# A change to a kernel

A Trainium2 kernel in Tile for eight cores. Each change is traced through the code before it is run; then its result is given, and at the end why.

## The inputs

From the reference program:

~~~python
kernel_name = 'mk_perceiver_d1_seqx_r4_b5b664'
~~~

The reference program's inputs, by name, type and shape, before any split over the cores:

~~~text
x: bfloat16 [64, 64, 256]
ctx_768: bfloat16 [64, 256, 192]
L0_xattn_Wq: bfloat16 [256, 512]
L0_xattn_Wk: bfloat16 [192, 512]
L0_xattn_Wv: bfloat16 [192, 512]
L0_xattn_Wo: bfloat16 [512, 256]
L0_xattn_bo: bfloat16 [256]
L0_attn_Wq: bfloat16 [256, 256]
L0_attn_bq: bfloat16 [256]
L0_attn_Wk: bfloat16 [256, 256]
L0_attn_bk: bfloat16 [256]
L0_attn_Wv: bfloat16 [256, 256]
L0_attn_bv: bfloat16 [256]
L0_attn_Wo: bfloat16 [256, 256]
L0_attn_bo: bfloat16 [256]
L0_attn_rw: bfloat16 [16, 16, 64]
L0_ffn_router_w: bfloat16 [256, 8]
L0_ffn_w_in: bfloat16 [8, 256, 256]
L0_ffn_b_in: bfloat16 [8, 256]
L0_ffn_w_out: bfloat16 [8, 256, 256]
L0_ffn_b_out: bfloat16 [8, 256]
~~~

## The kernel

This version passes the check below. Parts that the changes do not touch are left out, as marked.

~~~python
import concourse.bass as bass
import concourse.tile as tile
from concourse import libnrt, mybir
F32 = mybir.dt.float32
BF16 = mybir.dt.bfloat16
ALU = mybir.AluOpType
ACTF = mybir.ActivationFunctionType
AX = mybir.AxisListType
ET = mybir.EngineType
_CORES = ("core_a", "core_b", "hbm")
NT = 4
BIG = -3.0e38
def input_shard_spec():
    return {"x": (_CORES, None, None), "ctx_768": (_CORES, None, None)}
ARRIVAL = {("ctx", 0): 2650, "wk": 4200, ("x", 0): 4100, "wv": 5200, "wq": 6000, ("ctx", 1): 6600, ("x", 1): 7000,
# ... lines 16 to 40 stand in the diff
            self.writers.setdefault(k, []).append(s)
        for d in s.deps:
# ... lines 43 to 91 stand in the diff
    out = outs[0]
    V, S, G, P, D = nc.vector, nc.scalar, nc.gpsimd, nc.tensor, nc.sync
    with (
        tc.sbuf_pool(name="const", bufs=1) as cst,
# ... lines 96 to 101 stand in the diff
            D.dma_start(out=bc[nm][:], in_=ins[nm][:].unsqueeze(0).to_broadcast([128, 256]))
        def load_lw(nm):
            lw[nm] = cst.tile([128, 2, 256], BF16, name="l" + nm)
            D.dma_start(out=lw[nm][:], in_=ins["L0_attn_" + nm][:, :].rearrange("(k p) e -> p k e", p=128))
        bc, lw = {}, {}
        ctx = cst.tile([128, 8, 2, 192], BF16, name="ctx")
        ctxv = ins["ctx_768"][:, :, :].rearrange("b (p u) c -> p b u c", u=2)
        x_sb = cst.tile([128, NT, 256], BF16, name="x_sb")
        xv = ins["x"][:, :, :].rearrange("(t b) i d -> (b i) t d", t=NT)
        wk_sb = cst.tile([128, 2, 512], BF16, name="wk_sb")
        wv_sb = cst.tile([128, 2, 512], BF16, name="wv_sb")
        wq_sb = cst.tile([128, 2, 512], BF16, name="wq_sb")
        D.dma_start(out=ctx[:, 0:2], in_=ctxv[:, 0:2])
        for ab in range(2):
            D.dma_start(out=wk_sb[:, ab, :], in_=ins["L0_xattn_Wk"][64 * ab : 64 * ab + 128, :])
        D.dma_start(out=x_sb[:, 0:2], in_=xv[:, 0:2])
        for ab in range(2):
            D.dma_start(out=wv_sb[:, ab, :], in_=ins["L0_xattn_Wv"][64 * ab : 64 * ab + 128, :])
        D.dma_start(out=wq_sb[:], in_=ins["L0_xattn_Wq"][:, :].rearrange("(k p) e -> p k e", p=128))
        D.dma_start(out=ctx[:, 2:4], in_=ctxv[:, 2:4])
        D.dma_start(out=x_sb[:, 2:4], in_=xv[:, 2:4])
        D.dma_start(out=ctx[:, 4:8], in_=ctxv[:, 4:8])
        bcast("L0_xattn_bo")
        wo_sb = cst.tile([128, 4, 256], BF16, name="wo_sb")
        D.dma_start(out=wo_sb[:], in_=ins["L0_xattn_Wo"][:, :].rearrange("(k p) e -> p k e", p=128))
        bcast("L0_attn_bo")
        rw_sb = cst.tile([128, 2, 64], BF16, name="rw_sb")
        D.dma_start(out=rw_sb[:], in_=ins["L0_attn_rw"][:, :, :].rearrange("(m h) d f -> (h d) m f", m=2))
        lb = cst.tile([128, 2, 2], BF16, name="lb")
        for i, nm in enumerate(("bq", "bk")):
# ... lines 132 to 137 left out
        rt_sb = cst.tile([128, 2, 8], BF16, name="rt_sb")
        D.dma_start(out=rt_sb[:], in_=ins["L0_ffn_router_w"][:, :].rearrange("(k p) e -> p k e", p=128))
        bout = cst.tile([8, 256], BF16, name="bout")
        D.dma_start(out=bout[:], in_=ins["L0_ffn_b_out"][:, :])
        win = cst.tile([128, 8, 2, 256], BF16, name="win")
        wout = cst.tile([128, 8, 2, 256], BF16, name="wout")
        bin_b = cst.tile([128, 8, 2], BF16, name="bin_b")
        for i in range(2):
            D.dma_start(out=win[:, 4 * i : 4 * i + 4], in_=ins["L0_ffn_w_in"][4 * i : 4 * i + 4, :, :].rearrange("e (k p) h -> p e k h", p=128))
            if i == 0:
                D.dma_start(out=bin_b[:], in_=ins["L0_ffn_b_in"][:, :].rearrange("e (m p) -> p e m", p=128), allow_slow_non_contiguous=True)
            D.dma_start(out=wout[:, 4 * i : 4 * i + 4], in_=ins["L0_ffn_w_out"][4 * i : 4 * i + 4, :, :].rearrange("e (k p) h -> p e k h", p=128))
        ident = cst.tile([128, 128], BF16, name="ident")
        v_sb = cst.tile([128, 16, 8, 65], BF16, name="v_sb")
        vext = [cst.tile([128, 16, 17], BF16, name=f"vext{t}") for t in range(NT)]
        kvbd = [cst.tile([128, 2, 8, 34], BF16, name=f"kvbd{t}") for t in range(NT)]
        tops = [cst.tile([128, 2, 8], F32, name=f"top{i}") for i in range(2)]
# ... lines 155 to 161 stand in the diff
        binf = cst.tile([128, 8, 2], F32, name="binf")
        ctxT = cst.tile([128, NT, 2, 512], BF16, name="ctxT")
        kT = cst.tile([128, NT, 4, 512], BF16, name="kT")
        xnT = kp_.tile([128, 2, 512], BF16, name="xnT")
        qT = kp_.tile([128, 4, 512], BF16, name="qT")
        xb = kp_.tile([128, NT, 256], F32, name="xb")
        x1 = kp_.tile([128, NT, 256], F32, name="x1")
        x1b = kp_.tile([128, NT, 256], F32, name="x1b")
        xn2T = kp_.tile([128, 2, 512], BF16, name="xn2T")
        rden = kp_.tile([128, NT, 8], F32, name="rden")
        x2 = kp_.tile([128, NT, 256], F32, name="x2")
        xn3T = kp_.tile([128, 2, 512], BF16, name="xn3T")
        gT = kp_.tile([8, 512], BF16, name="gT")
        osb = [kp_.tile([128, 256], BF16, name=f"osb{t}") for t in range(NT)]
        plan = Plan()
        dma = plan.at
        box = {}
        def tile_of(key, shape, dt=BF16, pool=None, tag=None, bufs=None):
            if key not in box:
                nm = "_".join(str(k) for k in key) if isinstance(key, tuple) else key
                box[key] = (pool or kp_).tile(shape, dt, name=nm, **({"tag": tag, "bufs": bufs} if tag else {}))
            return box[key]
        def claim(b):
            if b.t is None:
                b.t = ps.tile([128, 512 if b.dt is F32 else 1024], b.dt, tag=b.tag, name="bank_" + b.tag, bufs=Plan.BANKS[b.tag])
            return b.t
        def pe(dur, fn, r, w, alloc=(), free=(), chain=0.0, mode="full"):
            plan.add({"PE": (dur, fn)}, r, w, alloc, free, chain, mode)
        def act(cols, fn, r, w, free=(), chain=0.0):
            plan.add({"ACT": (55 + 0.835 * cols, fn)}, r, w, (), free, chain)
        def dve(dur, fn, r, w, free=(), chain=0.0):
            plan.add({"DVE": (dur, fn)}, r, w, (), free, chain)
        def pool(dur, fn, r, w, chain=0.0):
            plan.add({"POOL": (dur, fn)}, r, w, (), (), chain)
        def evac(cols, dst, src, r, w, free=(), chain=0.0, fast=False):
            plan.add({"ACT": (55 + 0.835 * cols, lambda: S.copy(dst(), src())),
# ... lines 198 to 211 stand in the diff
                V.memset(vext[t][:, :, 16:17], 1.0)
            for t in range(NT):
                V.memset(kvbd[t][:], 0.0)
# ... lines 215 to 226 stand in the diff
                    V.tensor_reduce(out=par[:, q : q + 1], in_=idv[:, q], axis=AX.XY, op=ALU.add)
# ... lines 228 to 237 stand in the diff
            def stats(i):
                st = tile_of((nm, "st", i), [128, 6], F32)
                V.bn_stats(out=st[:], in_=src(i))
                V.bn_aggr(out=mv()[:, i, :], in_=st[:])
            def apply(i):
# ... lines 243 to 249 stand in the diff
                 [(nm, "var")], [(nm, "rs")], chain=ch)
            for i in range(n):
                dve(256, lambda i=i: apply(i), [(nm, "rs")], [keys_out[i]], chain=ch)
        def turn(dst, src, key_in, key_out, ch):
            b = Bank(BF16)
            def go():
                for k in range(2):
                    P.transpose(claim(b)[:, k * 128 : k * 128 + 128], src()[:, k * 128 : k * 128 + 128], ident[:])
            pe(132, go, [key_in], [b], [b], chain=ch)
            evac(256, dst, lambda: b.t[:, 0:256].rearrange("p (k c) -> p k c", k=2), [b], [key_out], [b], ch, fast=True)
        def context(t, ch):
            b = Bank(BF16, group="ctx")
            def turns():
                for ab in range(2):
                    for u in range(4):
                        P.transpose(claim(b)[:, ab * 512 + u * 128 : ab * 512 + u * 128 + 128],
                                    ctx[:, 2 * t + u // 2, u % 2, ab * 64 : ab * 64 + 128], ident[:])
# ... lines 267 to 279 left out
            def values(g, be, bo, low):
                je, jo = slice(256 * g, 256 * g + 128), slice(256 * g + 128, 256 * g + 256)
                if low:
                    P.matmul(be.t[:], B()[64:128, je], wv_sb[64:128, 1, :], start=False, stop=True)
                    P.matmul(bo.t[:], A()[0:64, jo], wv_sb[0:64, 0, :], start=False, stop=True)
                else:
                    P.matmul(claim(be)[:], A()[:, je], wv_sb[:, 0, :], start=True, stop=False)
                    P.matmul(claim(bo)[:], B()[:, jo], wv_sb[:, 1, :], start=True, stop=False)
            for fn, wkey in ((keys, "wk"), (values, "wv")):
# ... lines 289 to 291 left out
                for g in range(2):
                    pe(263, lambda g=g, bks=bks, fn=fn: fn(g, *bks[g], True), [(bks[g][0], "hi")], bks[g], chain=ch, mode="rows2")
                    for i in range(2):
                        bk = bks[g][i]
                        if fn is keys:
                            evac(512, lambda g=g, i=i: kT[:, t, 2 * g + i, :], lambda bk=bk: bk.t[:], [bk], [("kT", t)], [bk], ch)
                        else:
                            evac(512, lambda g=g, i=i: v_sb[:, 4 * t + 2 * g + i, :, 0:64],
                                 lambda bk=bk: bk.t[:].rearrange("p (h d) -> p h d", h=8), [bk], [("v", t)], [bk], ch)
        def queries(hf, ch):
            hs = slice(256 * hf, 256 * hf + 256)
# ... lines 303 to 306 left out
            def project(g, b):
                for pr in range(2):
                    for k in range(2):
                        e0 = (2 * g + pr) * 128
                        P.matmul(claim(b)[:, pr * 256 : pr * 256 + 256], wq_sb[:, k, e0 : e0 + 128], xnT[:, k, hs], start=(k == 0), stop=(k == 1))
            for g in range(2):
                b = Bank()
                pe(524, lambda g=g, b=b: project(g, b), [("xnT", hf), "wq"], [b], [b], chain=ch)
                evac(512, lambda g=g: qT[:, 2 * g : 2 * g + 2, hs], lambda b=b: b.t[:].rearrange("p (r c) -> p r c", r=2), [b], [("qT", hf)], [b], ch)
            for i in range(2):
# ... lines 317 to 323 stand in the diff
                for u in range(2):
                    j0 = bb * 256 + u * 128
                    for pr in range(4):
                        for hh in range(2):
                            r = slice(hh * 64, hh * 64 + 64)
# ... lines 329 to 335 stand in the diff
                    act(512, lambda bb=bb, hh=hh, sp=sp: S.activation(P_(bb)[:, hh].rearrange("p u r i -> p (u r i)"), sp[hh].t[:], ACTF.Exp, scale=0.125),
                        [sp[hh]], [("p", t)], [sp[hh]], ch)
            o_sb = lambda: tile_of(("o", t), [128, 8, 64])
            def weighted(g, b):
                ov = claim(b)[:, 0:260].rearrange("p (h e) -> p h e", h=4)
                for h4 in range(4):
                    h = 4 * g + h4
                    for u in range(2):
                        for bb in range(2):
                            P.matmul(ov[bb * 64 : bb * 64 + 64, h4, :], P_(bb)[:, h % 2, u, h // 2, :],
                                     v_sb[:, 4 * t + 2 * bb + u, h, :], start=(u == 0), stop=(u == 1), skip_group_check=True)
            def normalise(g, b):
                ov = b.t[:, 0:260].rearrange("p (h e) -> p h e", h=4)
                rd = rden[:, t, 4 * g : 4 * g + 4]
                V.reciprocal(rd, ov[:, :, 64])
                V.tensor_tensor(out=o_sb()[:, 4 * g : 4 * g + 4, :], in0=ov[:, :, 0:64],
                                in1=rd.unsqueeze(2).to_broadcast([128, 4, 64]), op=ALU.mult)
# ... lines 353 to 359 stand in the diff
                for k in range(4):
                    P.transpose(claim(bt)[:, k * 128 : k * 128 + 128], o_sb()[:, 2 * k : 2 * k + 2, :].rearrange("p h d -> p (h d)"), ident[:])
            def project():
                for k in range(4):
                    P.matmul(claim(by)[:, 0:256], oT()[:, k, :], wo_sb[:, k, :], start=(k == 0), stop=(k == 3))
            pe(264, turns, [("o", t)], [bt], [bt], chain=ch)
            evac(512, lambda: oT()[:].rearrange("p k c -> p (k c)"), lambda: bt.t[:, 0:512], [bt], [("oT", t)], [bt], ch, fast=True)
            pe(524, project, [("oT", t), "wo"], [by], [by], chain=ch)
            dve(335, lambda: V.tensor_tensor(out=x1[:, t, :], in0=xb[:, t, :], in1=by.t[:, 0:256], op=ALU.add), [by, ("xb", t)], [("x1", t)], [by], ch)
# ... lines 369 to 374 stand in the diff
            qp = lambda: tile_of(("qp", t), [128, 2, 2, 2, 128])
            A_ = lambda nm: tile_of((nm, t), [128, 2, 128])
            def project(nm, b):
                for m in range(2):
                    for k in range(2):
                        P.matmul(claim(b)[:, m * 128 : m * 128 + 128], lw[nm][:, k, m * 128 : m * 128 + 128], xn2T[:, k, ts],
                                 start=(k == 0), stop=(k == 1))
            for i, nm in ((1, "Wk"), (0, "Wq")):
# ... lines 383 to 390 stand in the diff
                          "DVE": (598, lambda: V.tensor_scalar(out=dst(), in0=b.t[:], scalar1=0.0, scalar2=None, op0=ALU.max))},
                         [b], [w], (), [b], ch)
            def kfeat(kb):
                for m in range(2):
                    for g in range(2):
                        rs = slice(64 * g, 64 * g + 64)
                        P.matmul(claim(kb[g])[:, m * 256 : m * 256 + 256], A_("Wk")[rs, m, :], rwbd[rs, m, :], start=True, stop=True)
            def qfeat(qb):
                for m in range(2):
                    for pr in range(2):
                        for g in range(2):
                            rs = slice(64 * g, 64 * g + 64)
                            c0 = (m * 2 + pr) * 128
                            P.matmul(claim(qb[g])[:, c0 : c0 + 128], rwbd[rs, m, pr * 128 : pr * 128 + 128], A_("Wq")[rs, m, :], start=True, stop=True)
            def values(b):
                for k in range(2):
                    P.matmul(claim(b)[:, 0:256], xn2T[:, k, ts], lw["Wv"][:, k, :], start=(k == 0), stop=(k == 1))
            kb, qb, bv = [Bank(), Bank()], [Bank(), Bank()], Bank()
# ... lines 409 to 418 left out
            at = lambda pr: (pr // 4, (pr % 4) // 2, pr % 2)
            def kvsum(bk):
                for bb in range(2):
                    r = slice(bb * 64, bb * 64 + 64)
                    P.matmul(claim(bk[bb])[:, 0:272], epsb[r, :], vext[t][r, :, :].rearrange("p h d -> p (h d)"),
                             start=True, stop=False, skip_group_check=True)
                for pr in range(8):
                    m, g, p2 = at(pr)
                    for bb in range(2):
                        r = slice(bb * 64, bb * 64 + 64)
                        P.matmul(claim(bk[bb])[:, pr * 34 : pr * 34 + 34], kp()[r, g, m, p2 * 128 : p2 * 128 + 128],
                                 vext[t][r, 2 * pr : 2 * pr + 2, :].rearrange("p h d -> p (h d)"),
                                 start=False, stop=(pr == 7), skip_group_check=True)
            def reads(bn):
                for bb in range(2):
                    P.matmul(claim(bn)[bb * 64 : bb * 64 + 64, 0:272], epsb[:, 0:64], kvbd[t][:, bb].rearrange("p r e -> p (r e)"),
                             start=True, stop=False, skip_group_check=True)
                for pr in range(8):
                    m, g, p2 = at(pr)
                    for bb in range(2):
                        P.matmul(claim(bn)[bb * 64 : bb * 64 + 64, pr * 34 : pr * 34 + 34], qp()[:, g, m, p2, bb * 64 : bb * 64 + 64],
                                 kvbd[t][:, bb, pr, :], start=False, stop=(pr == 7), skip_group_check=True)
            def normalise(bn):
                nv = bn.t[:, 0:272].rearrange("p (h e) -> p h e", h=16)
                rn = tile_of(("rn", t), [128, 16], F32)
                V.tensor_scalar(out=rn[:], in0=nv[:, :, 16], scalar1=1e-6, scalar2=None, op0=ALU.add)
                V.reciprocal(rn[:], rn[:])
                V.tensor_tensor(out=tile_of(("o2", t), [128, 16, 16])[:], in0=nv[:, :, 0:16],
                                in1=rn[:].unsqueeze(2).to_broadcast([128, 16, 16]), op=ALU.mult)
            def project2(by):
# ... lines 449 to 455 stand in the diff
                    evac(136, lambda bb=bb, rs=rs, cs=cs: kvbd[t][rs, bb, :, cs],
# ... lines 457 to 463 stand in the diff
            layernorm(lambda i: x2[:, t, :], 1, [("x2", t)], [("xn3", t)], ch, f"ln3_{t}")
            turn(lambda: xn3T[:, :, ts], lambda: box[f"ln3_{t}", 0], ("xn3", t), ("xn3T", t), ch)
        def router(hf, ch):
            T = lambda nm, shape, dt=F32: tile_of((nm, hf), [128, 2] + shape, dt)
            b, bt = Bank(), Bank(BF16)
            def logits(tt):
                tsl = slice((2 * hf + tt) * 128, (2 * hf + tt) * 128 + 128)
                for k in range(2):
                    P.matmul(claim(b)[:, tt * 8 : tt * 8 + 8], xn3T[:, k, tsl], rt_sb[:, k, :], start=(k == 0), stop=(k == 1))
            lgx, top = lgxs[hf], tops[hf]
            def best():
                mx = T("mx", [8])
                for tt in range(2):
                    V.max(out=mx[:, tt, :], in_=lgx[:, tt, 0:8])
                V.tensor_tensor(out=T("z", [8])[:], in0=lgx[:, :, 0:8], in1=mx[:, :, 0:1].to_broadcast([128, 2, 8]), op=ALU.subtract)
            def mark():
                V.tensor_copy(top[:, :, 0:2], T("mx", [8])[:, :, 0:2])
                for tt in range(2):
                    V.match_replace(out=T("rep", [14])[:, tt, :], in_to_replace=top[:, tt, :], in_values=lgx[:, tt, :], imm_value=BIG)
            def gates():
                th, z, pr, sm, rep = T("th", [8]), T("z", [8]), T("pr", [8]), T("sm", []), T("rep", [14])
                V.tensor_scalar(out=z[:], in0=th[:], scalar1=-1.0, scalar2=1.0, op0=ALU.mult, op1=ALU.add)
# ... lines 486 to 510 stand in the diff
                    P.matmul(claim(by)[:, tt * 256 : tt * 256 + 256], gT[:, hf * 256 + tt * 128 : hf * 256 + tt * 128 + 128], bout[:],
                             start=(tt == 0), stop=False, skip_group_check=True)
            def hidden(e, b):
# ... lines 514 to 536 stand in the diff
                    pe(262, lambda e=e, tt=tt: project(e, tt), [("hg", n), ("y0", hf), ("wout", e // 4)], [("y", n), ("ye", hf, tt)], chain=ch)
            for tt in range(2):
                t = 2 * hf + tt
                dve(335, lambda t=t, tt=tt: V.tensor_tensor(out=osb[t][:], in0=x2[:, t, :], in1=by.t[:, tt * 256 : tt * 256 + 256], op=ALU.add),
                    [("ye", hf, tt), ("x2", t)], [("osb", t)], [by] if tt else (), ch)
        for key, at in ARRIVAL.items():
            dma[key] = at
        late_constants()
        for hf in range(2):
            queries(hf, CH["q"][hf])
        for t in range(NT):
# ... lines 548 to 564 stand in the diff
            for arm in tc.SwitchCoreId([ET.Pool, ET.SP], n=128):
                rank = arm.logical % 8
                root = libnrt.PhysicalAddress.from_phys(
                    libnrt.logical_to_physical_core_id(arm.logical - rank, 0))
                if rank:
                    mask = libnrt.get_dma_mask_from_physical(arm.pa.phys, root.phys)
                    for t in range(NT):
                        cc.remote_dma(gath[:, t, rank - 1, :], osb[t][:], remote_sem=cc.sems[t],
                                      pid=root.pnc, routing_id=root.rid, dma_engine_mask=mask)
                else:
                    cc.wait_entry_barrier(synchronizes=[gath[:]])
                    for t in range(NT):
# ... lines 577 to 583 left out
~~~

## The check

Each version is built for the chip and then run in the instruction-level simulator with its race detector on. The run must end, and the outputs must be finite and agree with the reference within bounds. A version can fail by a data race, a semaphore race, a deadlock, NaN or inf, wrong values, a read of memory that it has not written, or a refusal by the build. The simulator fills memory that was never written with NaN and refuses most reads of bytes that still belong to an earlier tile. Tile gives a tile its slot at its first write; tiles of one tag take their slots in the order in which the code first writes them, while other ready work may be reordered; a deadlock over slots is found when the kernel is built.

## Change 1, to the kernel above

~~~diff
--- before.py
+++ after.py
@@ -16,25 +16,26 @@
            ("ctx", 2): 8200, ("ctx", 3): 8200, "bo": 8400, "wo": 9200, "bo2": 9400, "rw": 9600, "lb": 9800, "lWk": 10200,
            "lWq": 10600, "lWv": 11000, "bv": 11200, "lWo": 11600, "rt": 11800, "bout": 12000, ("win", 0): 13600, "bin": 14400,
            ("wout", 0): 16000, ("win", 1): 17600, ("wout", 1): 19200}
-CH = {"q": (0, 0), "c": (0, 0, 0, 0), "a": (0, 0, 0, 0), "l": (0, 0, 0, 0), "r": (0, 0), "e": (0, 0)}
+CH = {"q": (0, 0), "c": (0, 0, 0, 0), "a": (0, 0, 0, 0), "l": (0, 0, 0, 0), "r": (0, 0), "e": (0, 0), "g": 20000}
 class Bank:
     def __init__(self, dt=F32, tag="m", group=None):
         self.dt, self.tag, self.group, self.t = dt, tag, group, None
 class Step:
-    def __init__(self, opts, r, w, alloc, free, chain, mode):
-        self.opts, self.r, self.w, self.alloc, self.free, self.chain, self.mode = opts, r, w, alloc, free, chain, mode
-        self.deps, self.users, self.end, self.rank = set(), [], None, 0.0
+    def __init__(self, opts, r, w, alloc, free, chain, mode, lag):
+        self.opts, self.r, self.w, self.alloc, self.free = opts, r, w, alloc, free
+        self.chain, self.mode, self.lag = chain, mode, lag
+        self.deps, self.users, self.end, self.eng, self.rank = set(), [], None, None, 0.0
 class Plan:
-    BIAS = 0.0
     BANKS = {"m": 7, "y": 1}
     QUOTA = {"ctx": 4, "moe": 4}
-    LAT = 130.0
+    LAT = {"PE": 197.0, "DVE": 155.0, "ACT": 160.0, "POOL": 75.0, "SP": 2000.0}
     SWITCH = 109.0
-    SHARED = 350.0
+    SHARED = 0.0
+    PRIO = None
     def __init__(self):
         self.steps, self.writers, self.at = [], {}, {}
-    def add(self, opts, r=(), w=(), alloc=(), free=(), chain=0.0, mode=None):
-        s = Step(opts, r, w, alloc, free, chain, mode)
+    def add(self, opts, r=(), w=(), alloc=(), free=(), chain=0.0, mode=None, lag=None):
+        s = Step(opts, r, w, alloc, free, chain, mode, lag)
         for k in r:
             s.deps.update(self.writers.get(k, ()))
         for k in w:
@@ -43,49 +44,66 @@
             d.users.append(s)
         self.steps.append(s)
         return s
+    def ranks(self):
+        for s in reversed(self.steps):
+            dur, eng = min((o[0], e) for e, o in s.opts.items())
+            lag = s.lag or self.LAT[eng]
+            s.rank = dur + max((u.rank + lag for u in s.users), default=0.0)
     def order(self):
-        for s in reversed(self.steps):
-            dur = min(o[0] for o in s.opts.values())
-            s.rank = dur + max((u.rank + self.LAT for u in s.users), default=0.0)
+        self.ranks()
+        steps = self.steps
+        prio = self.PRIO or [s.chain - s.rank for s in steps]
+        index = {s: i for i, s in enumerate(steps)}
+        missing = [len(s.deps) for s in steps]
+        at = [max([self.at.get(k, 0.0) for k in s.r if not isinstance(k, Bank)], default=0.0) for s in steps]
+        ready = {i: {e: at[i] for e in s.opts} for i, s in enumerate(steps) if not s.deps}
         free_at, mode = {}, "full"
-        banks = {k: [0.0] * n for k, n in self.BANKS.items()}
-        quota = {k: [0.0] * n for k, n in self.QUOTA.items()}
-        left, done, out = list(self.steps), set(), []
-        while left:
+        pools = {k: [0.0] * n for k, n in {**self.BANKS, **self.QUOTA}.items()}
+        out = []
+        while ready:
             best = None
-            for s in left:
-                if not s.deps <= done:
-                    continue
-                ready = max([d.end + self.LAT for d in s.deps] + [self.at.get(k, 0.0) for k in s.r] + [0.0])
-                for have, want in ((banks, [b.tag for b in s.alloc]), (quota, [b.group for b in s.alloc if b.group])):
-                    for tag in set(want):
-                        av, n = sorted(have[tag]), want.count(tag)
-                        ready = max(ready, av[n - 1]) if ready is not None and len(av) >= n else None
-                if ready is None:
-                    continue
-                for eng, (dur, fn) in s.opts.items():
-                    start = max(ready + (self.SHARED if eng == "DVE" and len(s.opts) > 1 else 0.0), free_at.get(eng, 0.0))
+            for i, when in ready.items():
+                s, hold = steps[i], 0.0
+                if s.alloc:
+                    want = [b.tag for b in s.alloc] + [b.group for b in s.alloc if b.group]
+                    for k in set(want):
+                        n, av = want.count(k), sorted(pools[k])
+                        hold = max(hold, av[n - 1]) if len(av) >= n else 1e12
+                    if hold >= 1e12:
+                        continue
+                for eng, t in when.items():
+                    start = max(t, hold, free_at.get(eng, 0.0))
+                    if eng == "DVE" and len(when) > 1:
+                        start = max(start, t + self.SHARED)
                     if eng == "PE" and s.mode != mode:
                         start += self.SWITCH
-                    key = (start + self.BIAS * (s.chain > 0), s.chain - s.rank)
+                    key = (start, prio[i])
                     if best is None or key < best[0]:
-                        best = (key, s, eng, dur, fn, start)
-            key, s, eng, dur, fn, start = best
-            s.end = start + dur
+                        best = (key, i, eng)
+            (start, _), i, eng = best
+            s = steps[i]
+            dur, fn = s.opts[eng]
+            s.eng, s.end = eng, start + dur
             free_at[eng] = s.end
+            lag = s.lag or self.LAT[eng]
             if eng == "PE":
                 mode = s.mode
             for b in s.alloc:
-                banks[b.tag].remove(min(banks[b.tag]))
-                if b.group:
-                    quota[b.group].remove(min(quota[b.group]))
+                for k in (b.tag, b.group):
+                    if k:
+                        pools[k].remove(min(pools[k]))
             for b in s.free:
-                banks[b.tag].append(s.end + self.LAT)
-                if b.group:
-                    quota[b.group].append(s.end + self.LAT)
-            left.remove(s)
-            done.add(s)
+                for k in (b.tag, b.group):
+                    if k:
+                        pools[k].append(s.end + lag)
+            del ready[i]
+            for u in set(s.users):
+                j = index[u]
+                missing[j] -= 1
+                if not missing[j]:
+                    ready[j] = {e: max([at[j]] + [d.end + (60.0 if d.eng == e else d.lag or self.LAT[d.eng]) for d in u.deps]) for e in u.opts}
             out.append((start, eng, dur, fn, s))
+        assert len(out) == len(steps)
         return out
 def kernel(tc, ins, outs):
     nc = tc.nc
@@ -96,6 +114,7 @@
         tc.sbuf_pool(name="work", bufs=2) as wk,
         tc.sbuf_pool(name="keep", bufs=1) as kp_,
         tc.psum_pool(name="ps", bufs=2) as ps,
+        tc.tile_pool(name="dr", bufs=1, space=bass.MemoryType.DRAM) as dr,
     ):
         def bcast(nm):
             bc[nm] = cst.tile([128, 256], BF16, name="bc_" + nm)
@@ -155,7 +174,9 @@
         lgxs = [cst.tile([128, 2, 14], F32, name=f"lgx{i}") for i in range(2)]
         mhalf = cst.tile([128, NT], F32, name="mhalf")
         epsb = cst.tile([128, 128], BF16, name="epsb")
-        sel = cst.tile([8, 8, 128], BF16, name="sel")
+        flag = cst.tile([1, 1], mybir.dt.int32, name="flag")
+        gB = [cst.tile([128, 8, 256], BF16, name=f"gB{i}") for i in range(2)]
+        gd = [dr.tile([8, 256], BF16, name=f"gd{i}") for i in range(2)]
         par = cst.tile([128, 4], F32, name="par")
         rwbd = cst.tile([128, 2, 256], BF16, name="rwbd")
         lbf = cst.tile([128, 2, 2], F32, name="lbf")
@@ -198,14 +219,14 @@
                       "DVE": ((cols / (2 if fast else 1) + 62) / 0.96, lambda: V.tensor_copy(dst(), src()))}, r, w, (), free, chain)
         SM = 80.0
         def constants():
-            warm = tile_of("warm", [128, 512])
-            V.memset(warm[:], 0.0)
+            warm = gB[0][:, 0:2, :].rearrange("p e c -> p (e c)")
+            V.memset(warm, 0.0)
             V.memset(ident[:], 0.0)
             G.affine_select(out=ident[:], in_=ident[:], compare_op=ALU.not_equal, fill=1.0, base=0,
                             pattern=[[-1, 128]], channel_multiplier=1)
             b = Bank()
             for _ in range(4):
-                P.matmul(claim(b)[:], warm[:, 0:128], warm[:], start=True, stop=True)
+                P.matmul(claim(b)[:], warm[:, 0:128], warm, start=True, stop=True)
             V.memset(mhalf[:], -0.5)
             V.memset(v_sb[:, :, :, 64:65], 1.0)
             for t in range(NT):
@@ -215,12 +236,8 @@
             for hf in range(2):
                 V.memset(tops[hf][:, :, 2:8], BIG)
                 V.memset(lgxs[hf][:, :, 8:14], BIG)
-            V.memset(sel[:], 0.0)
             V.memset(epsb[:], 1e-6)
         def late_constants():
-            def seldiag():
-                G.affine_select(out=sel[:], in_=sel[:], compare_op=ALU.not_equal, fill=1.0, base=0,
-                                pattern=[[-1, 8], [0, 128]], channel_multiplier=1)
             def block_rw():
                 idv = ident[:].rearrange("p (a four d) -> p four a d", four=4, d=16)
                 for q in range(4):
@@ -228,10 +245,9 @@
                 for q in range(4):
                     V.tensor_scalar(out=rwbd[:, :, q * 64 : q * 64 + 64], in0=rw_sb[:], scalar1=par[:, q : q + 1],
                                     scalar2=None, op0=ALU.mult)
-            pool(1033, seldiag, (), ["sel"])
             pool(130, lambda: G.tensor_copy(lbf[:], lb[:]), ["lb"], ["lbf"])
             pool(140, lambda: G.tensor_copy(binf[:], bin_b[:]), ["bin"], ["binf"])
-            dve(1100, block_rw, ["rw"], ["rwbd"])
+            dve(1060, block_rw, ["rw"], ["rwbd"])
         def layernorm(src, n, keys_in, keys_out, ch, nm):
             mv = lambda: tile_of((nm, "mv"), [128, n, 2], F32)
             rs = lambda: tile_of((nm, "rs"), [128, n], F32)
@@ -243,7 +259,7 @@
                 V.tensor_scalar(out=tile_of((nm, i), [128, 256])[:], in0=src(i), scalar1=mv()[:, i, 0:1],
                                 scalar2=rs()[:, i : i + 1], op0=ALU.subtract, op1=ALU.mult)
             for i in range(n):
-                dve(480, lambda i=i: stats(i), [keys_in[i]], [(nm, "mv")], chain=ch)
+                dve(537, lambda i=i: stats(i), [keys_in[i]], [(nm, "mv")], chain=ch)
             dve(SM, lambda: V.tensor_scalar(out=rs()[:], in0=mv()[:, :, 1], scalar1=1e-5, scalar2=None, op0=ALU.add),
                 [(nm, "mv")], [(nm, "var")], chain=ch)
             pool(340 + 165 * n, lambda: G.tensor_tensor(out=rs()[:], in0=rs()[:], in1=mhalf[:, 0:n], op=ALU.pow),
@@ -317,7 +333,7 @@
                 t = 2 * hf + i
                 pool(623, lambda t=t: G.tensor_tensor(out=xb[:, t, :], in0=x_sb[:, t, :], in1=bc["L0_xattn_bo"][:], op=ALU.add),
                      [("x", hf), "bo"], [("xb", t)], ch)
-        def xattn(t, ch):
+        def xattn(t, ch, safe=False):
             P_ = lambda bb: tile_of(("p", t, bb), [128, 2, 2, 4, 64])
             def scores(bb, sp):
                 tok = slice(t * 128 + bb * 64, t * 128 + bb * 64 + 64)
@@ -329,7 +345,25 @@
                             c0 = (u * 4 + pr) * 64
                             P.matmul(claim(sp[hh])[:, c0 : c0 + 64], kT[r, t, pr, j0 : j0 + 128], qT[r, pr, tok],
                                      start=True, stop=True, skip_group_check=True)
-            for bb in range(2):
+            def shifted(h):
+                pr, hh = h // 2, h % 2
+                r = slice(hh * 64, hh * 64 + 64)
+                b, bt = Bank(), Bank(BF16)
+                mx = tile_of(("mx_s", h % 2), [128, 2], F32)
+                pn = tile_of(("pn_s", h % 2), [128, 256])
+                for bb in range(2):
+                    P.matmul(claim(b)[bb * 64 : bb * 64 + 64, 0:256], qT[r, pr, t * 128 + bb * 64 : t * 128 + bb * 64 + 64],
+                             kT[r, t, pr, bb * 256 : bb * 256 + 256], start=True, stop=True)
+                V.tensor_reduce(out=mx[:, 0:1], in_=b.t[:, 0:256], axis=AX.X, op=ALU.max)
+                V.tensor_scalar(out=mx[:, 1:2], in0=mx[:, 0:1], scalar1=-0.125, scalar2=None, op0=ALU.mult)
+                S.activation(pn[:], b.t[:, 0:256], ACTF.Exp, bias=mx[:, 1:2], scale=0.125)
+                for u in range(2):
+                    P.transpose(claim(bt)[:, u * 128 : u * 128 + 128], pn[:, u * 128 : u * 128 + 128], ident[:])
+                for bb in range(2):
+                    V.tensor_copy(P_(bb)[:, hh, :, pr, :], bt.t[:, 0:256].rearrange("p (u b i) -> p b u i", u=2, b=2)[:, bb])
+            for h in range(8 if safe else 0):
+                plan.add({"DVE": (0, lambda h=h: shifted(h))}, (), (), (), (), ch)
+            for bb in range(0 if safe else 2):
                 sp = [Bank(), Bank()]
                 pe(264, lambda bb=bb, sp=sp: scores(bb, sp), [("kT", t), ("qT", t // 2)], sp, sp, chain=ch, mode="rows2")
                 for hh in range(2):
@@ -353,7 +387,7 @@
             for g in range(2):
                 b = Bank()
                 pe(264, lambda g=g, b=b: weighted(g, b), [("p", t), ("v", t)], [b], [b], chain=ch, mode="cols2")
-                dve(480, lambda g=g, b=b: normalise(g, b), [b], [("o", t)], [b], ch)
+                dve(552, lambda g=g, b=b: normalise(g, b), [b], [("o", t), ("rden", t)], [b], ch)
             bt, by = Bank(BF16), Bank()
             oT = lambda: tile_of(("oT", t), [128, 4, 128])
             def turns():
@@ -369,6 +403,21 @@
             pool(623, lambda: G.tensor_tensor(out=x1b[:, t, :], in0=x1[:, t, :], in1=bc["L0_attn_bo"][:], op=ALU.add), [("x1", t), "bo2"], [("x1b", t)], ch + 2000)
             layernorm(lambda i: x1[:, t, :], 1, [("x1", t)], [("xn2", t)], ch, f"ln2_{t}")
             turn(lambda: xn2T[:, :, t * 128 : t * 128 + 128], lambda: box[f"ln2_{t}", 0], ("xn2", t), ("xn2T", t), ch)
+        def check():
+            b = Bank()
+            ok = tile_of("ok", [128, NT, 8], F32)
+            n = tile_of("n_ok", [128, 2], F32)
+            nb = tile_of("n_okb", [128, 2])
+            def count():
+                V.tensor_scalar(out=ok[:], in0=rden[:], scalar1=1e18, scalar2=None, op0=ALU.is_le)
+                V.scalar_tensor_tensor(out=ok[:], in0=rden[:], scalar=1e-18, in1=ok[:], op0=ALU.is_ge, op1=ALU.mult)
+                V.tensor_reduce(out=n[:, 0:1], in_=ok[:], axis=AX.XY, op=ALU.add)
+                V.tensor_copy(nb[:, 0:1], n[:, 0:1])
+                V.memset(nb[:, 1:2], 1.0)
+            dve(450, count, [("rden", t) for t in range(NT)], ["nok"], chain=CH["g"])
+            pe(60, lambda: P.matmul(claim(b)[0:1, 0:1], nb[:, 0:1], nb[:, 1:2], start=True, stop=True), ["nok"], [b], [b], chain=CH["g"])
+            dve(SM, lambda: V.tensor_scalar(out=flag[:], in0=b.t[0:1, 0:1], scalar1=128.0 * NT * 8 - 0.5, scalar2=None, op0=ALU.is_lt),
+                [b], ["flag"], [b], CH["g"])
         def linear(t, ch):
             ts = slice(t * 128, t * 128 + 128)
             kp = lambda: tile_of(("kp", t), [128, 2, 2, 256])
@@ -383,8 +432,8 @@
                 b = Bank()
                 pe(270, lambda nm=nm, b=b: project(nm, b), [("xn2T", t), "l" + nm], [b], [b], chain=ch)
                 for m in range(2):
-                    plan.add({"ACT": (165, lambda nm=nm, b=b, m=m, i=i: S.activation(A_(nm)[:, m, :], b.t[:, m * 128 : m * 128 + 128], ACTF.Identity, bias=lbf[:, i, m : m + 1])),
-                              "DVE": (200, lambda nm=nm, b=b, m=m, i=i: V.tensor_scalar(out=A_(nm)[:, m, :], in0=b.t[:, m * 128 : m * 128 + 128], scalar1=lbf[:, i, m : m + 1], scalar2=None, op0=ALU.add))},
+                    plan.add({"ACT": (251, lambda nm=nm, b=b, m=m, i=i: S.activation(A_(nm)[:, m, :], b.t[:, m * 128 : m * 128 + 128], ACTF.Identity, bias=lbf[:, i, m : m + 1])),
+                              "DVE": (258, lambda nm=nm, b=b, m=m, i=i: V.tensor_scalar(out=A_(nm)[:, m, :], in0=b.t[:, m * 128 : m * 128 + 128], scalar1=lbf[:, i, m : m + 1], scalar2=None, op0=ALU.add))},
                              [b, "lbf"], [(nm, t)], (), [b] if m else (), ch)
             def relu(dst, b, w):
                 plan.add({"ACT": (482, lambda: S.activation(dst(), b.t[:], ACTF.Relu)),
@@ -449,7 +498,7 @@
                 for k in range(2):
                     P.matmul(claim(by)[:, 0:256], box["o2T", t][:, k, :], lw["Wo"][:, k, :], start=(k == 0), stop=(k == 1))
             bk, bn, by = [Bank(), Bank()], Bank(), Bank()
-            pe(420, lambda: kvsum(bk), [("kp", t), ("vext", t)], bk, bk, chain=ch, mode="rows2")
+            pe(450, lambda: kvsum(bk), [("kp", t), ("vext", t)], bk, bk, chain=ch, mode="rows2")
             for bb in range(2):
                 for hh in range(2):
                     rs, cs = slice(64 * hh, 64 * hh + 64), slice(17 * hh, 17 * hh + 17)
@@ -457,7 +506,7 @@
                          lambda bb=bb, rs=rs, cs=cs: bk[bb].t[:, 0:272].rearrange("p (r e) -> p r e", r=8)[rs, :, cs],
                          [bk[bb]], [("kvbd", t)], [bk[bb]] if hh else (), ch)
             pe(420, lambda: reads(bn), [("qp", t), ("kvbd", t)], [bn], [bn], chain=ch, mode="cols2")
-            dve(640, lambda: normalise(bn), [bn], [("o2", t)], [bn], ch)
+            dve(839, lambda: normalise(bn), [bn], [("o2", t)], [bn], ch)
             turn(lambda: tile_of(("o2T", t), [128, 2, 128])[:], lambda: box["o2", t][:].rearrange("p h d -> p (h d)"), ("o2", t), ("o2T", t), ch)
             pe(262, lambda: project2(by), [("o2T", t), "lWo"], [by], [by], chain=ch)
             dve(335, lambda: V.tensor_tensor(out=x2[:, t, :], in0=x1b[:, t, :], in1=by.t[:, 0:256], op=ALU.add), [by, ("x1b", t)], [("x2", t)], [by], ch)
@@ -486,25 +535,29 @@
                 V.reciprocal(z[:], z[:])
                 V.scalar_tensor_tensor(out=pr[:], in0=th[:], scalar=1.0, in1=z[:], op0=ALU.add, op1=ALU.mult)
                 V.tensor_reduce(out=sm[:], in_=pr[:], axis=AX.X, op=ALU.add)
+                V.scalar_tensor_tensor(out=th[:], in0=rep[:, :, 0:8], scalar=BIG, in1=pr[:], op0=ALU.is_equal, op1=ALU.mult)
                 V.reciprocal(sm[:], sm[:])
-                V.scalar_tensor_tensor(out=pr[:], in0=rep[:, :, 0:8], scalar=BIG, in1=pr[:], op0=ALU.is_equal, op1=ALU.mult)
-                V.tensor_tensor(out=T("gb", [8], BF16)[:], in0=pr[:], in1=sm[:].unsqueeze(2).to_broadcast([128, 2, 8]), op=ALU.mult)
+                V.tensor_tensor(out=T("gb", [8], BF16)[:], in0=th[:], in1=sm[:].unsqueeze(2).to_broadcast([128, 2, 8]), op=ALU.mult)
             def turns():
                 for tt in range(2):
                     P.transpose(claim(bt)[0:8, tt * 128 : tt * 128 + 128], T("gb", [8], BF16)[:, tt, :], ident[:])
             for tt in range(2):
                 pe(70, lambda tt=tt: logits(tt), [("xn3T", 2 * hf + tt), "rt"], [b], [b] if tt == 0 else (), chain=ch)
             evac(16, lambda: lgx[:, :, 0:8], lambda: b.t[:, 0:16].rearrange("p (t e) -> p t e", t=2), [b], [("lg", hf)], [b], ch)
-            dve(300, best, [("lg", hf)], [("z", hf)], (), ch)
+            dve(366, best, [("lg", hf)], [("z", hf)], (), ch)
             act(16, lambda: S.activation(T("th", [8])[:], T("z", [8])[:], ACTF.Tanh, scale=0.5), [("z", hf)], [("th", hf)], chain=ch)
-            dve(300, mark, [("z", hf)], [("rep", hf)], (), ch)
-            dve(800, gates, [("th", hf), ("rep", hf)], [("gb", hf)], chain=ch)
+            dve(364, mark, [("z", hf)], [("rep", hf)], (), ch)
+            dve(1200, gates, [("th", hf), ("rep", hf)], [("gb", hf)], chain=ch)
             pe(132, turns, [("gb", hf)], [bt], [bt], chain=ch)
             dve(200, lambda: V.tensor_copy(gT[:, hf * 256 : hf * 256 + 256], bt.t[0:8, 0:256]), [bt], [("gT", hf)], [bt], ch)
+            hs = slice(hf * 256, hf * 256 + 256)
+            plan.add({"SP": (500, lambda: D.dma_start(out=gd[hf][:], in_=gT[:, hs]))}, [("gT", hf)], [("gd", hf)], chain=ch, lag=2000.0)
+            plan.add({"SP": (500, lambda: D.dma_start(out=gB[hf][:], in_=gd[hf][:].unsqueeze(0).to_broadcast([128, 8, 256])))},
+                     [("gd", hf)], [("gB", hf)], chain=ch, lag=3000.0)
         def experts(hf, ch):
             hs = slice(hf * 256, hf * 256 + 256)
             by = Bank(tag="y")
-            H = lambda e: tile_of(("h", hf, e), [128, 2, 256], pool=wk, tag="h", bufs=4)
+            H = lambda e: tile_of(("h", hf, e), [128, 2, 256], pool=wk, tag="h", bufs=8)
             HG = lambda e: tile_of(("hg", hf, e), [128, 2, 256], pool=wk, tag="hg", bufs=4)
             def bias():
                 for tt in range(2):
@@ -514,23 +567,20 @@
                 for m in range(2):
                     for k in range(2):
                         P.matmul(claim(b)[:, m * 256 : m * 256 + 256], win[:, e, k, m * 128 : m * 128 + 128], xn3T[:, k, hs], start=(k == 0), stop=(k == 1))
-            def spread(e, b):
-                P.matmul(claim(b)[:, 0:256], sel[:, e, :], gT[:, hs], start=True, stop=True)
-            def gate(e, b):
-                V.tensor_tensor(out=HG(e)[:], in0=H(e)[:], in1=b.t[:, 0:256].unsqueeze(1).to_broadcast([128, 2, 256]), op=ALU.mult)
+            def gate(e):
+                V.tensor_tensor(out=HG(e)[:], in0=H(e)[:], in1=gB[hf][:, e, :].unsqueeze(1).to_broadcast([128, 2, 256]), op=ALU.mult)
             def project(e, tt):
                 for k in range(2):
                     P.matmul(claim(by)[:, tt * 256 : tt * 256 + 256], HG(e)[:, k, tt * 128 : tt * 128 + 128], wout[:, e, k, :],
                              start=False, stop=(e == 7 and k == 1), skip_group_check=True)
             for e in range(8):
-                b, bg = Bank(group="moe"), Bank(group="moe")
+                b = Bank(group="moe")
                 n = 8 * hf + e
                 pe(524, lambda e=e, b=b: hidden(e, b), [("xn3T", 2 * hf), ("xn3T", 2 * hf + 1), ("win", e // 4)], [b], [b], chain=ch)
                 for m in range(2):
-                    act(256, lambda e=e, b=b, m=m: S.activation(H(e)[:, m, :], b.t[:, m * 256 : m * 256 + 256], ACTF.Gelu_apprx_tanh, bias=binf[:, e, m : m + 1]),
-                        [b, "binf", ("hg", n - 4), "exps"], [("h", n)], [b] if m else (), ch)
-                pe(131, lambda e=e, bg=bg: spread(e, bg), [("gT", hf), "sel"], [bg], [bg], chain=ch)
-                dve(598, lambda e=e, bg=bg: gate(e, bg), [bg, ("h", n), ("y", n - 4)], [("hg", n)], [bg], ch)
+                    act(363, lambda e=e, b=b, m=m: S.activation(H(e)[:, m, :], b.t[:, m * 256 : m * 256 + 256], ACTF.Gelu_apprx_tanh, bias=binf[:, e, m : m + 1]),
+                        [b, "binf", ("hg", n - 8), "exps"], [("h", n)], [b] if m else (), ch)
+                dve(331, lambda e=e: gate(e), [("gB", hf), ("h", n), ("y", n - 4)], [("hg", n)], (), ch)
                 if e == 0:
                     pe(262, bias, [("gT", hf), "bout"], [("y0", hf)], [by], chain=ch)
                 for tt in range(2):
@@ -548,17 +598,37 @@
             context(t, CH["c"][t])
         for t in range(NT):
             xattn(t, CH["a"][t])
+        check()
         for t in range(NT):
             linear(t, CH["l"][t])
         for hf in range(2):
             router(hf, CH["r"][hf])
         plan.writers["exps"] = [w for t in range(NT) for w in plan.writers["p", t]]
-        for hf in range(2):
-            experts(hf, CH["e"][hf])
+        experts(0, CH["e"][0])
+        cut = len(plan.steps)
+        experts(1, CH["e"][1])
+        first = set(plan.steps[:cut])
         with tc.manual_schedule(engines={ET.PE, ET.Activation, ET.DVE, ET.Pool}):
             constants()
-            for start, eng, dur, fn, s in plan.order():
-                fn()
+            order = plan.order()
+            for start, eng, dur, fn, s in order:
+                if s in first:
+                    fn()
+            unsafe = nc.values_load(flag[0:1, 0:1], min_val=0, max_val=1)
+            with tc.If(unsafe > 0):
+                main, plan = plan, Plan()
+                for t in range(NT):
+                    xattn(t, 0.0, safe=True)
+                    linear(t, 0.0)
+                for hf in range(2):
+                    router(hf, 0.0)
+                experts(0, 0.0)
+                for s in plan.steps:
+                    fn = s.opts["ACT"][1] if "ACT" in s.opts else next(iter(s.opts.values()))[1]
+                    fn()
+            for start, eng, dur, fn, s in order:
+                if s not in first:
+                    fn()
         gath = kp_.tile([128, NT, 7, 256], BF16, name="gath")
         outv = out[:, :, :].rearrange("b i d -> (b i) d").rearrange("(r t p) d -> t p r d", r=8, t=NT)
         with tc.collective(replica_groups=[list(range(8))], shared_outs=[gath[:]], sems=NT) as cc:
~~~

### Trace

1. The diff in order.
   - `CH` gains `"g"`. `Step`, `Plan.add` and `order` are rewritten with per-engine lags.
   - A DRAM pool `dr` is opened. `sel` goes; `flag` [1,1] int32, `gB` (2 x 4096 B per partition) and `gd` (2 x [8,256] DRAM) come.
   - `warm` becomes a view of `gB[0]`; `seldiag` is removed.
   - `xattn` gets `safe`/`shifted`, with tiles `mx_s` and `pn_s`.
   - `normalise` now also writes the key `("rden", t)`. `check()` writes `flag`.
   - The router reorders `gates` and adds two SP DMAs, `gT` to `gd` to `gB`.
   - In `experts`, tag `h` goes from 4 to 8 slots and tag `hg` stays at 4; `spread` and its bank go, and `gate` reads `gB`.
   - At the end: the steps before `cut`, `values_load`, a `tc.If` that re-emits attention, linear, router and `experts(0)`, then the rest.

2. Scheduler. Can a step be lost or issued before a producer? `missing = [len(s.deps) ...]` counts a set, and `for u in set(s.users)` lowers it once per distinct producer, so the count is exact. A step with `alloc` waits while `len(av) < n`. A shortage that never lifts empties `best`, and the unpacking fails loudly. Quota `moe` is 4 and each expert now takes one. `kvsum` asks two banks out of 7. This remains feasible.

3. Splitting the order at `cut`. Does any step of `first` depend on a step of `experts(1)`? Dependencies come only from earlier `add` calls, so no. Does the bank order survive? `claim` calls `ps.tile` as each function is emitted, so the first part claims and frees its own banks. Tag `y` has one bank: `by` of half 0 is last read by the `osb` step for `tt=1`, which is in `first`. The branch makes new `Bank` objects, and half 1 claims after it.

4. `warm` in `gB[0]`. Indices `0:2` over [8,256] give 512 contiguous bf16 columns, written by the memset before the four matmuls read them. The later `D.dma_start(out=gB[hf][:], ...)` overwrites the same tile, so Tile orders that write after the matmul reads.

5. Gate broadcast. `gd[hf][:]` is [8,256], and `unsqueeze(0).to_broadcast([128, 8, 256])` matches `gB` [128,8,256]. The Trainium skill's DMA page says two DMAs are not ordered by their queue and the second must wait for the first's semaphore. `gd` is a tile of a Tile pool, so the read after the write is tracked and that wait is generated. `gate` takes `gB[hf][:, e, :].unsqueeze(1).to_broadcast([128, 2, 256])`, the same values that `sel` used to spread.

6. `check`. `rden` is [128,4,8]; all eight `normalise` steps write `("rden", t)`, so `count` follows them. Each partition counts to 32, exact in bf16. The matmul [128,1] x [128,1] gives 4096, and the threshold is 4095.5. `flag` is int32, written by VectorE from PSUM and read by `values_load`. The data types are legal and every byte that is read has a writer.

7. `gates`. `th` is read into `z` and `pr` before being overwritten by the mask product, and `gb` now reads `th`. The division by `sm` is unchanged in value.

8. `shifted`. The score matmuls fill both 64-partition halves of `b` before `V.tensor_reduce`. `bias=mx[:, 1:2]` is [128,1]. The transposes write bf16 into a BF16 bank. The copy takes a [128,2,64] piece matching `P_(bb)[:, hh, :, pr, :]`. The `safe` closures use `P_` tiles already made in the main pass. Tiles of `kp_` have a name each and one slot, so writing such a tile again in the branch is only a WAR/WAW dependency.

9. Are all tiles reused by the branch in that position? `tile_of` returns `box[key]` if present, and no printed line clears `box` when `main, plan = plan, Plan()` runs. So `H(e)` in the branch's `experts(0, 0.0)` returns the main pass's tile `("h", 0, e)`, and `HG(e)` the main pass's `("hg", 0, e)`.

10. Tag `h`. `bufs=8`: the main pass first writes e = 0..7 into slots 0..7, one each. The branch writes the same eight tiles again. Tiles `("h", 1, e)` are first written after the branch, since their steps are not in `first`. Each waits for a release that lies earlier in the program. No cycle here.

11. Tag `hg`. `bufs=4`, and half 0 alone has eight tiles.
   - In the main pass `gate(0)`..`gate(3)` take slots 0..3.
   - `gate(4)` first writes `("hg", 0, 4)` and needs a slot that one of tiles 0..3 gives back; by order that is tile 0.
   - A tile's release depends on all its accessors. Before this change, the last accessors of tile 0 were the two `project(0, tt)`, earlier than `gate(4)`; hence the key `("y", n - 4)`.
   - Now the branch emits `gate(0)` again, with `out=HG(e)[:]` on the same tile object, and `project(0, tt)` reads it again. Those are accessors of tile 0, after every `first` step.

12. Does the cycle close? `gate(4)` of the main pass stands on DVE ahead of the branch, and `manual_schedule` fixes DVE's order. It waits for tile 0's release. The release waits for the branch's `gate(0)` and `project(0, tt)`. Those stand behind `gate(4)` on DVE. Tiles 1, 2 and 3 are likewise written again in the branch, so no other slot comes free. The `If` is traced whatever `flag` holds, so its accesses count even if the branch would never be taken. Could an earlier release be granted? Then the branch would write a tile that has lost its slot, also a refusal, but release after all accessors leads to the slot cycle first.

13. Remaining places. PSUM tag `m` in the branch uses new banks emitted in program order. SBUF grows by 8192 for `gB` and 4096 for `h`, less 2048 for `sel` and 1024 for `warm`, plus about 1 KiB for `pn_s`, roughly 10 KiB. The whole total cannot be formed, because lines are left out.

14. Weighing. Numerics, the DRAM bounce, the flag and tag `h` hold on the printed lines. The certain fault is tag `hg`: eight half-0 tiles in four slots, all accessed again through `box` inside the `If`. The forecast is that the build finds a deadlock over slots at the main pass's `gate(4)`. A refusal for space is the lesser possibility.

Verdict before the run: it deadlocks (chance of passing: 13 in 100).

### Result

The version deadlocked.

~~~text
concourse.bass_interp.DeadlockException: Deadlock detected!
Tile hg_0_6_1518 (needed by I-1519, InstTensorTensor from kernel.py::571) is waiting for a slot of tag 'hg' of pool 'work' (bufs=4); all of that tag's slots are held by hg_0_0_1504, hg_0_1_1512, hg_0_2_1502, hg_0_3_1508.
If the tiles on a line above must be live at the same time, raise bufs= for their tag or give some of them another tag.
Core 0, ins I-1523, InstTensorTensor from kernel.py::571 deadlocked waiting for instruction I-1519, InstTensorTensor from kernel.py::571 to start in instruction I-1523
Core 0, ins I-1529, InstTensorTensor from kernel.py::571 deadlocked waiting for instruction I-1523, InstTensorTensor from kernel.py::571 to start in instruction I-1529
Core 0, ins I-1532, InstMatmult from kernel.py::574 deadlocked waiting for instruction I-1519, InstTensorTensor from kernel.py::571 to complete in instruction I-1532
Core 0, ins I-1533, InstMatmult from kernel.py::574 deadlocked waiting for instruction I-1519, InstTensorTensor from kernel.py::571 to complete in instruction I-1533
Core 0, ins I-1533, InstMatmult from kernel.py::574 deadlocked waiting for instruction I-1532, InstMatmult from kernel.py::574 to start in instruction I-1533
Core 0, ins I-1536, InstMatmult from kernel.py::574 deadlocked waiting for instruction I-1533, InstMatmult from kernel.py::574 to start in instruction I-1536
Core 0, ins I-1537, InstMatmult from kernel.py::574 deadlocked wai
~~~

## Trying a fix

Steps 9, 11 and 12 found this. The message's hg_0_6_1518, needed by I-1519, stands for their `gate(4)`; its four holders, hg_0_0 to hg_0_3, are the reused tiles. The branch needs its own `hg` tiles; eight slots would cost 4096 B more. Tag `h` fits.

~~~diff
--- before.py
+++ after.py
@@ -618,4 +618,6 @@
             with tc.If(unsafe > 0):
                 main, plan = plan, Plan()
+                for e in range(8):
+                    box.pop(("hg", 0, e))
                 for t in range(NT):
                     xattn(t, 0.0, safe=True)
~~~

Every half-0 step has been emitted when the keys are popped, so the main pass's `hg` tiles end before the `If`. The branch's eight new tiles take turns in the four slots, as its PSUM banks do, and no space is added. The remaining risk is a fault that the deadlock hid: the register load and the branch inside the manual schedule. Chance of passing: 70 in 100.

The patched version passed the check.

The run confirms that taking the eight `("hg", 0, e)` keys out of `box` before the branch clears the deadlock, and that SBUF has room; the patched version was not run on a chip. The patch cures the fault: it adds no order beyond waits for slots and gives up no part of the change. The check asked for no other edit; the run does not show that the branch was taken, so it does not vouch for the values that the branch computes.

## Why change 1 failed

The deciding rule is Tile's: a slot is given back only after every access to its tile in the traced code, the arm of an `If` included. The wait closes because the main pass's DVE writer cannot move behind that arm: `manual_schedule` fixes DVE's order, and the arm writes that writer's tile again.

Before the change `experts` was emitted once per half, so `box` gave no tile to a second pass, and the key `("y", n - 4)` placed each writer after the old tile's readers.

On a chip. The build stops while the instructions are being ordered, so no program exists and nothing reaches a chip.

The trace in hindsight. The forecast was right. Steps 9, 11 and 12 decided it.

Step 11 is false in taking `gate(4)` for the first writer to lack a slot, and so in "by order that is tile 0": the planner reorders experts. The fifth tile is `hg_0_6`, and the trailing numbers 1502, 1504, 1508, 1512 likely give first writes 2, 0, 3, 1. With `("y", n - 4)`, tile 6 follows expert 2's projections.

Steps 12 and 14 repeat it. In "It waits for tile 0's release" the first writer to wait is `gate(6)`, and it waits for any of the four slots; "at the main pass's `gate(4)`" should name `gate(6)`. Step 12 is also false in "Those stand behind `gate(4)` on DVE" as far as it covers `project(0, tt)`: that is a PE matmul, held because it reads what the branch's `gate(0)` writes on DVE.

The growth of roughly 10 KiB in step 13 stands. The run of the patched version settles the space doubt of steps 13 and 14; step 12's early-release alternative did not occur.

To carry over. When emitted code is traced a second time through a cache of tiles, list the tiles of each rotating tag that get a late access, and count the slots an earlier writer still needs before that point.
